# A change to a kernel

A Trainium2 kernel in raw Bass. Each change is traced through the code before it is run; then its result is given, and at the end why.

## The inputs

The reference program's inputs, by name, type and shape:

~~~text
x: float32 [4, 512, 512]
ctx_2048: float32 [4, 512, 512]
g_xattn: float32 [2]
g_ffn: float32 [2]
L0_xattn_w: float32 [512]
L0_xattn_u: float32 [512]
L0_ffn_w1: float32 [2048, 512]
L0_ffn_w2: float32 [2048, 512]
L0_ffn_w3: float32 [512, 2048]
L1_xattn_wq: float32 [512, 512]
L1_xattn_bq: float32 [512]
L1_xattn_wkv: float32 [1024, 512]
L1_xattn_bkv: float32 [1024]
L1_xattn_wp: float32 [512, 512]
L1_xattn_bp: float32 [512]
L1_ffn_gamma: float32 [512]
L1_ffn_W: float32 [512, 512]
~~~

## The kernel

This version passes the check below. Parts that the changes do not touch are left out, as marked.

~~~python
from contextlib import ExitStack
import concourse.bass as bass
from concourse import mybir
F32 = mybir.dt.float32
F16 = mybir.dt.float16
ALU = mybir.AluOpType
ACT = mybir.ActivationFunctionType
AX = mybir.AxisListType
P = 128
BATCH, SEQ, D = 4, 512, 512
TOK = BATCH * SEQ // P
TB = SEQ // P
# ... lines 13 to 18 left out
HEADS, DH = 16, 32
HG = P // DH
SCALE = DH ** -0.5
RND = 12582912.0
XUP = 1024.0
WUP = 256.0
LN_EPS = 1e-5
def up_to(eng, sem, value):
    if isinstance(value, int) and value <= 0:
        return
    eng.wait_ge(sem, value)
class Chain:
    def __init__(self, eng, sem):
        self.eng, self.sem, self.base, self.n = eng, sem, 0, 0
    def link(self, ins):
        ins.then_inc(self.sem, 1)
        self.n += 1
        self.eng.wait_ge(self.sem, self.base + self.n)
    def turn(self, per_turn, k):
        self.before, self.per_turn = self.base + self.n, per_turn
        self.base, self.n = self.before + per_turn * k, 0
# ... lines 40 to 42 left out
def flamingo_kernel(nc, x, ctx_2048, g_xattn, g_ffn, w, u, w1, w2, w3, wq, bq, wkv, bkv, wp, bp, gamma, wl, out):
    stack = ExitStack()
    with stack:
        def sb(name, shape, dt):
            return stack.enter_context(nc.sbuf_tensor(name, shape, dt))
        def sem(name):
            return stack.enter_context(nc.semaphore(name))
# ... lines 50 to 58 left out
        X = sb("X", [P, TOK, D], F32)
        WQT = sb("WQT", [P, DB, D], F16)
# ... lines 61 to 67 left out
        gam_all = sb("gam_all", [P, D], F32)
        swp_all = sb("swp_all", [P, D], F32)
        vec = sb("vec", [P, 64], F32)
        W_, U_, BQ, BK = vec[:, 0:4], vec[:, 4:8], vec[:, 8:12], vec[:, 12:16]
        TG = vec[:, 16:20]
        NWP, UP = vec[:, 20:24], vec[:, 24:28]
        DEC, US, UM = vec[:, 28:32], vec[:, 32:36], vec[:, 36:40]
        ABSM, SWQP, RWQP = vec[:, 40:48], vec[:, 48:56], vec[:, 56:64]
# ... lines 76 to 85 left out
        held = sb("held", [P, 4], F32)
        st1, mv1, rs1 = sb("st1", [P, TB, 6], F32), sb("mv1", [P, TB, 2], F32), sb("rs1", [P, TB], F32)
# ... lines 88 to 98 left out
        B = sb("B", [P, NB], F16)
# ... lines 100 to 110 left out
        CTX = part(TB * D, F32, "p (t d) -> p t d", t=TB)
        XN = part(TB * D, F32, "p (t d) -> p t d", t=TB)
# ... lines 113 to 121 left out
        YT = part(512, F32)
# ... lines 123 to 143 left out
        PR = [A[:, 16384 + 1024 * n:16384 + 1024 * (n + 1)].bitcast(F32) for n in range(8)]
        QALL = part(2 * DB * TOK * P, F16, "p (h k s) -> p h k s", h=2, k=DB)
        LX, LI = part(D, F32), part(D, F16)
        LT = part(D, F16, "p (k t) -> p k t", k=DB)
        SXB, DIAG = part(P, F32), part(P, F32)
        QF, QB = part(D, F32, "p (k t) -> p k t", k=DB), part(D, F32, "p (k t) -> p k t", k=DB)
        QM, QSC, QR = part(4, F32), part(4, F32), part(4, F32)
        VB = part(TB * D, F32, "p (t d) -> p t d", t=TB)
        NMX = part(16, F32, "p (t j) -> p t j", t=TB)
        NHL = part(32, F16, "p (t h j) -> p t h j", t=TB, h=2)
        CT = part(512, F16)
        OT, SM = part(512, F32), part(512, F32)
        RDEN = part(16, F32)
        sc3 = part(64, F32, "p (n t) -> p n t", t=TB)
        FV, FR, ZM, ZAM, ZR, ZSC = (sc3[:, n, 0:2] for n in range(6))
        OM, OSC, OR, OST = (part(TOK, F32) for _ in range(4))
        used[0] = 0
        OALL = part(TOK * D, F32, "p (t d) -> p t d", t=TOK)
# ... lines 162 to 167 left out
        Z = part(2 * D, F32, "p (t d) -> p t d", t=2)
# ... lines 169 to 172 left out
        bank = [stack.enter_context(nc.psum_tensor(f"bank{n}", [P, 512], F32)) for n in range(8)]
# ... lines 174 to 178 left out
        dve_step, act_step, pool_step = sem("dve_step"), sem("act_step"), sem("pool_step")
# ... lines 180 to 183 left out
        wl_sum, wl_mean_ps, swp_diag, swp_ps = sem("wl_sum"), sem("wl_mean_ps"), sem("swp_diag"), sem("swp_ps")
        small_turned, small_out_act, small_out_dve = sem("small_turned"), sem("small_out_act"), sem("small_out_dve")
        vT_ps, ctx_hi, ctx_vt, ctx_lo = sem("vT_ps"), sem("ctx_hi"), sem("ctx_vt"), sem("ctx_lo")
        xn_ready, kT_ps, exp_k, exp_f, e_ready = sem("xn_ready"), sem("kT_ps"), sem("exp_k"), sem("exp_f"), sem("e_ready")
        ev_ready, ue_ready, uev_ready, scans_done = sem("ev_ready"), sem("ue_ready"), sem("uev_ready"), sem("scans_done")
        ratio_ready, y_ready, yT_ps, mixed = sem("ratio_ready"), sem("y_ready"), sem("yT_ps"), sem("mixed")
        signs, abs_done, wT_ps, wT_out = sem("signs"), sem("abs_done"), sem("wT_ps"), sem("wT_out")
        key_ps, key_f, key_hi, key_lo, val_ps, val_sb = sem("key_ps"), sem("key_f"), sem("key_hi"), sem("key_lo"), sem("val_ps"), sem("val_sb")
        k_out, v_out = [sem("k_out0"), sem("k_out1")], [sem("v_out0"), sem("v_out1")]
        means_in, means_ps, ff_scales = sem("means_in"), sem("means_ps"), sem("ff_scales")
        st2, rstd2, xhl = sem("st2"), sem("rstd2"), sem("xhl")
        pxn_done, xt_done, xu_done, lx_done = sem("pxn_done"), sem("xt_done"), sem("xu_done"), sem("lx_done")
        xhi, xlo = sem("xhi"), sem("xlo")
        a_ps, b_ps, silu_done, h_done, t_done, u_done = sem("a_ps"), sem("b_ps"), sem("silu_done"), sem("h_done"), sem("t_done"), sem("u_done")
        d_done, hi_done, lo_done = sem("d_done"), sem("hi_done"), sem("lo_done")
        hT_in, xT_in = [sem(f"hT_in{j}") for j in range(FC)], [sem(f"xT_in{a}") for a in range(2)]
        down_ps, down_read, ff_done = sem("down_ps"), sem("down_read"), sem("ff_done")
        area_free = sem("area_free")
        st3, rstd3, qs3, rnd3, li3, diag3 = sem("st3"), sem("rstd3"), sem("qs3"), sem("rnd3"), sem("li3"), sem("diag3")
        lt_out, sx_ps, qp_ps, qb_ready = sem("lt_out"), sem("sx_ps"), sem("qp_ps"), sem("qb_ready")
        qf_ready, q_hi, q_lo = sem("qf_ready"), sem("q_hi"), sem("q_lo")
        kv_in, q_in = [sem(f"kv_in{g}") for g in range(DB)], [sem(f"q_in{g}") for g in range(DB)]
        ks_ones, row_ps, row_max, c_parts, c_ps, ct_ready, c_in = (
            sem("ks_ones"), sem("row_ps"), sem("row_max"), sem("c_parts"), sem("c_ps"), sem("ct_ready"), sem("c_in"))
        acc_done, sum_ps, x_biased = sem("acc_done"), sem("sum_ps"), sem("x_biased")
        st_ps, exp_done, pv_tile, ot_ready, sm_ready = sem("st_ps"), sem("exp_done"), sem("pv_tile"), sem("ot_ready"), sem("sm_ready")
        o_ps, s_ps, den_ready, o_norm = sem("o_ps"), sem("s_ps"), sem("den_ready"), sem("o_norm")
# ... lines 211 to 217 stand in the diff
                    + [(ints[n].rearrange("p k d -> p (k d)"), t, g) for n, t in enumerate((WQT, WPT, WLT)) for g in range(2)])
        bank_rows = lambda g: bank16[g % 4].rearrange("p (t k r) -> p k t r", t=2, k=DB)
        turned_rows = lambda g: T_GROUPS[g][1][:, :, 256 * T_GROUPS[g][2]:256 * T_GROUPS[g][2] + 256].rearrange(
            "p k (t r) -> p k t r", t=2)
        UNITS = TOK // 2
        LAG = 3
        def pipeline(eng, step):
            for s in range(LAG):
                step(s, lambda u: 0 <= u < UNITS)
            with eng.Fori(LAG, UNITS) as s:
                step(s, lambda u: True)
            for s in range(UNITS, UNITS + LAG):
                step(s, lambda u: 0 <= u < UNITS)
        def batches(eng, turn_):
            turn_(0, True, False)
            with eng.Fori(1, BATCH - 1) as b:
                turn_(b, False, False)
            turn_(BATCH - 1, False, True)
        def there(u):
            return not isinstance(u, int) or u >= 0
        def following(b, g):
            return (b, g + 1) if g < DB - 1 else (b + 1, 0)
        def x_turned(eng, k, a):
            eng.wait_ge(xT_in[a], (k + 1) * 16)
        def preceding(b, g):
            return (b, g - 1) if g else (b - 1, DB - 1)
        block = stack.enter_context(nc.Block())
        @block.sync
        def _(sp):
            for to, frm in ((vrows[0:4, :], by_block(w)), (vrows[4:8, :], by_block(u)), (vrows[8:12, :], by_block(bq)),
                            (vrows[12:16, :], by_block(bkv[0:D])),
                            (TG[:, 0:2], on_all(g_xattn, 2)), (TG[:, 2:4], on_all(g_ffn, 2)),
                            (bv_all[:, :], on_all(bkv[D:2 * D], D)), (bp_all[:, :], on_all(bp, D)),
                            (gam_all[:, :], on_all(gamma, D))):
                sp.dma_start(to, frm).then_inc(small_in, 16)
            sp.dma_start(wkv_raw.rearrange("p (k d) -> p k d", d=D), tiled(wkv)).then_inc(wkv_in, 16)
            sp.dma_start(X[:, 0:TB, :], x_rows[:, 0:TB, :]).then_inc(x_in[0], 16)
# ... lines 255 to 258 left out
            for b in range(1, BATCH):
                sp.dma_start(X[:, TB * b:TB * b + TB, :], x_rows[:, TB * b:TB * b + TB, :]).then_inc(x_in[b], 16)
# ... lines 261 to 324 left out
            def load_q(b, g):
# ... lines 326 to 328 left out
                for slot, part_ in ((0, 0), (1, 1), (2, 0)):
                    for j in range(HG):
                        sp.dma_start(QS[DH * slot:DH * slot + DH, HG * g + j, :],
                                     QALL[DH * j:DH * j + DH, part_, g, bass.ds(b * SEQ, SEQ)]
# ... lines 333 to 350 left out
            def store(s, live):
                if live(s - LAG):
                    u = s - LAG
                    sp.wait_ge(z_added, u + 1)
                    sp.dma_start(out_rows[:, bass.ds(u * 2, 2), :], X[:, bass.ds(u * 2, 2), :]).then_inc(out_done, 16)
            pipeline(sp, store)
            sp.wait_ge(out_done, 16 * UNITS)
        @block.gpsimd
        def _(pool):
            step = Chain(pool, pool_step)
            for t in (id32, id16):
                step.link(nc.gpsimd.memset(t[:, :], 0.0))
# ... lines 363 to 367 left out
            nc.gpsimd.memset(held[:, :], 0.0)
            step.link(nc.gpsimd.memset(half[:, :], -0.5))
            nc.gpsimd.iota(IOTA, pattern=[[1, SEQ]], base=0, channel_multiplier=0,
                           allow_small_or_imprecise_dtypes=True).then_inc(consts_set, 1)
            for b in range(BATCH):
                cols = slice(TB * b, TB * b + TB)
                pool.wait_ge(stats_ready, b + 1)
                step.link(nc.gpsimd.tensor_scalar(rs[:, cols], mv[:, cols, 1], 1.0, LN_EPS, ALU.mult, ALU.add))
                step.link(nc.gpsimd.tensor_tensor(rs[:, cols], rs[:, cols], half[:, cols], ALU.pow))
                step.link(nc.gpsimd.tensor_tensor(shift[:, cols], mv[:, cols, 0], rs[:, cols], ALU.mult))
                nc.gpsimd.tensor_scalar(shift[:, cols], shift[:, cols], -1.0, 0.0, ALU.mult, ALU.add).then_inc(rstd_ready, 1)
            pool.wait_ge(vec_act, 2)
            def low_context(b, k):
# ... lines 381 to 385 left out
                nc.gpsimd.tensor_tensor(CL[:, k, :], VT[:, k, :], CH[:, k, :], ALU.subtract).then_inc(ctx_lo, 1)
# ... lines 387 to 397 left out
            def mix(b, first, last):
                for k in range(DB):
# ... lines 400 to 414 left out
                    nc.gpsimd.tensor_tensor(KHL[k % 2][:, 1, :], KF, KHL[k % 2][:, 0, :],
                                            ALU.subtract).then_inc(key_lo, 1)
# ... lines 417 to 426 left out
            def prep(i):
                pool.wait_ge(st2, i + 1)
                step.link(nc.gpsimd.tensor_tensor(rs1[:, 0:1], mv1[:, 0, 1:2], eps[:, 0:1], ALU.add))
                step.link(nc.gpsimd.tensor_tensor(rs1[:, 0:1], rs1[:, 0:1], half[:, 0:1], ALU.pow))
                step.link(nc.gpsimd.tensor_tensor(nm1[:, 0:1], mv1[:, 0, 0:1], rs1[:, 0:1], ALU.mult))
                nc.gpsimd.tensor_tensor(sh1[:, 0:1], held[:, 1:2], nm1[:, 0:1], ALU.subtract).then_inc(rstd2, 1)
            def prep_lo(i):
                pool.wait_ge(xhl, i + 1)
                pool.wait_ge(xhi, i + 1)
                nc.gpsimd.tensor_tensor(PHL[:, 1, :], PD, PHL[:, 0, :], ALU.subtract).then_inc(xlo, 1)
            def lo_part(i, j):
# ... lines 438 to 441 left out
                nc.gpsimd.tensor_tensor(HLb[j][:, 1, :], Db[j % 2], HLb[j][:, 0, :], ALU.subtract).then_inc(lo_done, 1)
            def q_rstd(u):
                pool.wait_ge(st3, u + 1)
                step.link(nc.gpsimd.tensor_tensor(rs1[:, 1:2], mv1[:, 1, 1:2], eps[:, 0:1], ALU.add))
                step.link(nc.gpsimd.tensor_tensor(rs1[:, 1:2], rs1[:, 1:2], half[:, 0:1], ALU.pow))
                step.link(nc.gpsimd.tensor_tensor(nm1[:, 1:2], mv1[:, 1, 0:1], rs1[:, 1:2], ALU.mult))
                nc.gpsimd.tensor_tensor(sh1[:, 1:2], held[:, 1:2], nm1[:, 1:2], ALU.subtract).then_inc(rstd3, 1)
# ... lines 449 to 452 left out
            def q_low(u):
                pool.wait_ge(q_hi, u + 1)
                nc.gpsimd.tensor_tensor(held[:, 0:1], held[:, 1:2], held[:, 1:2], ALU.add)
                cols = bass.ds(u * P, P)
                nc.gpsimd.tensor_tensor(QALL[:, 1, :, cols], QB, QALL[:, 0, :, cols], ALU.subtract).then_inc(q_lo, 1)
# ... lines 458 to 478 left out
            with pool.Fori(2, TOK // 2 - 1) as k:
                step.turn(12, k - 2)
                tiles(k, False)
            step.turns_over(TOK // 2 - 3)
# ... lines 483 to 495 left out
            def add_weights(b, first, last):
                for g in range(DB):
                    n = b * DB + g
                    for t in (1, 2):
                        for j in range(HG):
# ... lines 501 to 505 left out
                            nc.gpsimd.tensor_tensor(ACC[j], PR[j] if t == 1 else ACC[j], PR[(HG * t + j) % 8],
                                                    ALU.add).then_inc(acc_done, 1)
                    rows = X[:, bass.ds(n, 1), :].rearrange("p a d -> p (a d)")
                    nc.gpsimd.tensor_tensor(rows, rows, bp_all[:, :], ALU.add).then_inc(x_biased, 1)
            batches(pool, add_weights)
            pool.wait_ge(x_biased, TOK)
            def out_step(s, live):
                if live(s - 2):
                    pool.wait_ge(st4, s - 1)
                    nc.gpsimd.tensor_tensor(FR, FV, half[:, 0:2], ALU.pow).then_inc(f_ready, 1)
                if live(s - 1):
                    u = s - 1
                    pool.wait_ge(ro_ready, u + 1)
                    on_both = lambda v: v[:, :].rearrange("p (a d) -> p a d", a=1).to_broadcast([P, 2, D])
                    nc.gpsimd.tensor_tensor(RO, RO, on_both(swp_all), ALU.mult).then_inc(ro_scaled, 1)
                    pool.wait_ge(ro_scaled, u + 1)
                    nc.gpsimd.tensor_tensor(held[:, 0:1], held[:, 1:2], held[:, 1:2], ALU.add)
                    rows = X[:, bass.ds(u * 2, 2), :]
                    nc.gpsimd.tensor_tensor(rows, rows, RO, ALU.add).then_inc(x3_ready, 1)
            pipeline(pool, out_step)
        @block.scalar
        def _(act):
            step = Chain(act, act_step)
            act.wait_ge(wkv_in, 16)
            nc.scalar.activation(wkv_hi, wkv_raw, ACT.Copy, scale=WUP).then_inc(wkv_hi_done, 1)
            act.wait_ge(vec_dve, 1)
            nc.scalar.activation(vec[:, 28:40], vec[:, 28:40], ACT.Exp).then_inc(vec_act, 1)
            nc.scalar.activation(TG, TG, ACT.Tanh).then_inc(vec_act, 1)
# ... lines 534 to 552 left out
            def normed(b):
                act.wait_ge(rstd_ready, BATCH)
                up_to(act, kT_ps, DB * b)
                for t in range(TB):
                    i = b * TB + t
                    last_ = nc.scalar.activation(XN[:, t, :], X[:, bass.ds(i, 1), :].rearrange("p a d -> p (a d)"),
                                                 ACT.Identity, bias=shift[:, bass.ds(i, 1)], scale=rs[:, bass.ds(i, 1)])
                last_.then_inc(xn_ready, 1)
            def exponentials(b, k):
# ... lines 562 to 565 left out
                nc.scalar.activation(FT, IOTA, ACT.Exp, scale=NWP[:, k:k + 1]).then_inc(exp_f, 1)
            def weights_out(b, k):
                s = b * DB + k
                act.wait_ge(wT_ps, s + 1)
                rows = bass.ds(s * P, P)
                nc.scalar.copy(W1T[:, :, rows], bank16[4][:, 0:512].rearrange("p (k r) -> p k r", k=DB))
                nc.scalar.copy(W2T[:, :, rows], bank16[4][:, 512:1024].rearrange("p (k r) -> p k r", k=DB))
                nc.scalar.copy(W3T[:, DB * k:DB * k + DB, bass.ds(b * P, P)],
                               bank16[5][:, 0:512].rearrange("p (k r) -> p k r", k=DB)).then_inc(wT_out, 1)
            def mix(b, first, last):
                for k in range(DB):
# ... lines 577 to 589 left out
                    nc.scalar.activation(KF, bank[6][:, :], ACT.Identity, bias=BK[:, k:k + 1],
                                         scale=1.0 / WUP).then_inc(key_f, 1)
# ... lines 592 to 602 left out
                    for n in range(3):
                        ins = nc.scalar.activation(JUNK, wst[k % 2][:, n, :], ACT.Abs,
                                                   accum_out=absw[:, n, bass.ds(s, 1)])
                        if n < 2:
                            step.link(ins)
# ... lines 608 to 614 left out
            with act.Fori(1, BATCH - 1) as b:
                step.turn(2 * DB, b - 1)
                mix(b, False, False)
            step.turns_over(BATCH - 2)
# ... lines 619 to 621 left out
            row = lambda i: X[:, bass.ds(i, 1), :].rearrange("p a d -> p (a d)")
            def prep_norm(i):
                act.wait_ge(rstd2, i + 1)
                up_to(act, xt_done, i)
                nc.scalar.activation(PXN, row(i), ACT.Identity, bias=sh1[:, 0:1], scale=rs1[:, 0:1]).then_inc(pxn_done, 1)
            def prep_round(i):
                act.wait_ge(xt_done, i + 1)
                nc.scalar.activation(PT, PT, ACT.Copy, bias=RND).then_inc(xu_done, 1)
# ... lines 630 to 632 left out
            def silu(c, q):
                act.wait_ge(a_ps, c + 1)
                up_to(act, h_done, c - 1)
                nc.scalar.activation(SAb[q], bank[q][:, :], ACT.Silu, scale=SA).then_inc(silu_done, 1)
            def round_up(c, q):
                act.wait_ge(t_done, c + 1)
                act.wait_ge(silu_done, c + 1)
                nc.scalar.activation(bank[q][:, :], Tb[q], ACT.Copy, bias=RND).then_inc(u_done, 1)
# ... lines 641 to 644 left out
            def q_norm(u):
                act.wait_ge(rstd3, u + 1)
                up_to(act, li3, u)
                nc.scalar.activation(LX, row(u), ACT.Identity, bias=sh1[:, 1:2], scale=rs1[:, 1:2]).then_inc(lx_done, 1)
            def q_round(u):
                act.wait_ge(qs3, u + 1)
                nc.scalar.activation(LX, LX, ACT.Copy, bias=RND, scale=QR[:, 0:1]).then_inc(rnd3, 1)
# ... lines 652 to 657 left out
            def q_bias(u):
                act.wait_ge(qf_ready, u + 1)
                up_to(act, q_lo, u)
                for k in range(DB):
                    last_ = nc.scalar.activation(QB[:, k, :], QF[:, k, :], ACT.Identity, bias=BQ[:, k:k + 1],
                                                 scale=SWQP[:, k:k + 1])
                last_.then_inc(qb_ready, 1)
                act.wait_ge(qb_ready, u + 1)
                nc.scalar.copy(QALL[:, 0, :, bass.ds(u * P, P)], QB).then_inc(q_hi, 1)
# ... lines 667 to 715 left out
                n = b * DB + g
                act.wait_ge(c_ps, n + 1)
                up_to(act, c_in, n * 32)
                nc.scalar.copy(CT[0:8, :], bank16[4][0:8, 0:512]).then_inc(ct_ready, 1)
            def ot_out(b, g):
                n = b * DB + g
                act.wait_ge(pv_tile, n * TB + TB)
                up_to(act, o_ps, n)
                nc.scalar.copy(OT, bank[6][:, :]).then_inc(ot_ready, 1)
            def attend(b, first, last):
                for g in range(DB):
                    n = b * DB + g
                    for t in range(TB):
                        if t == 0 and not (first and g == 0):
                            ot_out(*preceding(b, g))
                        up_to(act, pv_tile, n * TB + t - 1)
                        for j in range(HG):
                            if t == TB - 1 and j == 2 and not (last and g == DB - 1):
                                c_out(*following(b, g))
                            if t == 1:
                                up_to(act, sum_ps, n)
                            else:
                                up_to(act, acc_done, n * 8 + (j - 3 if t == 0 else j + 1))
                            act.wait_ge(st_ps, n * 16 + HG * t + j + 1)
                            nc.scalar.activation(PR[(HG * t + j) % 8], bank[2 + j % 2][:, :], ACT.Exp,
                                                 scale=SCALE).then_inc(exp_done, 1)
# ... lines 742 to 753 stand in the diff
                    for t in range(2):
# ... lines 755 to 760 stand in the diff
                    nc.scalar.copy(ZT.rearrange("p n t -> p (n t)"), bank16[5]).then_inc(zt_out, 1)
                if live(s):
# ... lines 763 to 775 stand in the diff
            pe.wait_ge(consts_set, 4)
            pe.wait_ge(small_in, 16 * NSMALL)
            turn(bank[6][:, 0:4 * DB], vrows[:, :], id32[0:4 * DB, 0:4 * DB]).then_inc(vec_ps, 1)
            for g, (src, _, n) in enumerate(T_GROUPS):
                if g == 0:
                    pe.wait_ge(wkv_hi_done, 1)
                if g == 4:
                    pe.wait_ge(wkv_lo_done, 1)
                if g in (8, 10, 12):
                    pe.wait_ge(ints_done, g // 2 - 3)
                if g >= 4:
                    pe.wait_ge(small_out_act if g % 2 == 0 else small_out_dve, (g - 4) // 2 + 1)
                if g == 12:
                    pass
                rows = src.rearrange("p (t k d) -> p t k d", k=DB, d=P)
                for t in range(2):
                    for k in range(DB):
                        last = turn(bank16[g % 4][:, (DB * t + k) * P:(DB * t + k + 1) * P], rows[:, 2 * n + t, k, :],
                                    id16[:, :])
                last.then_inc(small_turned, 1)
                if g == 7:
                    pe.wait_ge(wl_sum, 1)
                    pe.wait_ge(vec_dve, 1)
                    mm(bank[6][:, 0:1], ones[:, :], PART[:, 3:4], start=True, stop=True).then_inc(wl_mean_ps, 1)
            pe.wait_ge(swp_diag, 1)
            mm(bank[7][:, :], ones[:, :], T32[:, 2, :], start=True, stop=True).then_inc(swp_ps, 1)
            pe.wait_ge(small_out_act, 8)
            pe.wait_ge(small_out_dve, 7)
            def key_turn(b, k):
# ... lines 805 to 808 left out
                for t in range(TB):
                    last_ = turn(bank[0][:, t * P:t * P + P], XN[:, t, k * P:k * P + P], id32[:, :])
                last_.then_inc(kT_ps, 1)
            def context_turn(b):
# ... lines 813 to 816 left out
                for k in range(DB):
# ... lines 818 to 820 left out
                    for t in range(TB):
                        last_ = turn(bank[1 + k % 2][:, t * P:t * P + P], CTX[:, t, k * P:k * P + P], id32[:, :])
                    last_.then_inc(vT_ps, 1)
            def y_turn(s):
                pe.wait_ge(y_ready, s + 1)
                up_to(pe, mixed, s)
                for t in range(TB):
                    last_ = turn(bank[3][:, t * P:t * P + P], YT[:, t * P:t * P + P], id32[:, :])
                last_.then_inc(yT_ps, 1)
            parts = [(p, j) for p in range(3) for j in range(DB)]
            operands = ((WKVH, CH), (WKVL, CH), (WKVH, CL))
            def mix(b, first, last):
                for k in range(DB):
# ... lines 834 to 841 left out
                    for p, j in parts:
# ... lines 843 to 845 left out
                        last_ = mm(bank[6][:, :], wt[:, j, k * P:k * P + P], cx[:, j, :],
                                   start=(p == 0 and j == 0), stop=(p == 2 and j == DB - 1))
                    last_.then_inc(key_ps, 1)
# ... lines 849 to 851 left out
                    for p, j in parts:
                        wt, cx = operands[p]
                        last_ = mm(bank[7][:, :], cx[:, j, k * P:k * P + P], wt[:, j, D:2 * D],
                                   start=(p == 0 and j == 0), stop=(p == 2 and j == DB - 1))
                    last_.then_inc(val_ps, 1)
# ... lines 857 to 860 left out
                    for n in range(3):
                        for j in range(DB):
                            q = DB * n + j
                            last_ = turn(bank16[4 + q // 8][:, q % 8 * P:q % 8 * P + P], wsg[:, n, j * P:j * P + P],
                                         id16[:, :])
                    last_.then_inc(wT_ps, 1)
# ... lines 867 to 894 left out
            def q_turn(u):
                pe.wait_ge(li3, u + 1)
                up_to(pe, lt_out, u)
                for k in range(DB):
                    turn(bank16[4][:, k * P:k * P + P], LI[:, k * P:k * P + P], id16[:, :])
                pe.wait_ge(diag3, u + 1)
                mm(bank[4][:, D // 2:D // 2 + P], ones[:, :], DIAG, start=True, stop=True).then_inc(sx_ps, 1)
            def q_project(u):
                pe.wait_ge(lt_out, u + 1)
                up_to(pe, qf_ready, u)
                for k in range(DB):
                    for j in range(DB):
                        last_ = mm(bank[7][:, k * P:k * P + P], WQT[:, j, k * P:k * P + P], LT[:, j, :],
                                   start=(j == 0), stop=(j == DB - 1))
                last_.then_inc(qp_ps, 1)
# ... lines 910 to 945 left out
            def c_turn(b, g):
# ... lines 947 to 949 left out
                for t in range(TB):
                    last_ = turn(bank16[4][0:8, t * P:t * P + P], NHL[:, t, :, :].rearrange("p h j -> p (h j)"), id16[:, :])
                last_.then_inc(c_ps, 1)
# ... lines 953 to 959 left out
            def weigh(b, g, t):
# ... lines 961 to 964 left out
                for j in range(HG):
                    last_ = mm(bank[6][DH * j:DH * j + DH, :], VB[:, t, (HG * g + j) * DH:(HG * g + j + 1) * DH],
                               PR[(HG * t + j) % 8], start=(t == 0), stop=(t == TB - 1))
                last_.then_inc(pv_tile, 1)
            def sum_weights(b, g):
# ... lines 970 to 974 left out
                for j in range(HG):
                    last_ = mm(bank[7][DH * j:DH * j + DH, :], ones[:, 0:DH], PR[HG * (TB - 1) % 8 + j], start=False, stop=True)
                last_.then_inc(sum_ps, 1)
            def o_turn(b, g):
# ... lines 979 to 981 left out
                for t in range(TB):
                    last_ = turn(bank[5][:, t * P:t * P + P], OT[:, t * P:t * P + P], id32[:, :])
                last_.then_inc(o_ps, 1)
            def sum_turn(b, g, final=False):
# ... lines 986 to 988 left out
                for t in range(TB):
                    last_ = turn(bank[4][:, t * P:t * P + P], SM[:, t * P:t * P + P], id32[:, :])
                last_.then_inc(s_ps, 1)
# ... lines 992 to 1033 left out
            def turn_pair(to, src, done):
                for t in range(2):
                    for k in range(DB):
                        last_ = turn(to[:, (DB * t + k) * P:(DB * t + k + 1) * P], src[:, t, k * P:k * P + P], id16[:, :])
                last_.then_inc(done, 1)
            def project(first_bank, src, wt, done):
                for t in range(2):
                    for k in range(DB):
                        last_ = mm(bank[first_bank + t][:, :], src[:, DB * t + k, :], wt[:, k, :],
                                   start=(k == 0), stop=(k == DB - 1))
                last_.then_inc(done, 1)
            def out_step(s, live):
                if live(s - 3):
                    u = s - 3
                    pe.wait_ge(zi_ready, u + 1)
                    up_to(pe, zt_out, u)
                    turn_pair(bank16[5], ZI, zi_ps)
                if live(s):
                    pe.wait_ge(oi_ready, s + 1)
                    up_to(pe, oit_out, s)
                    turn_pair(bank16[4], OI, oi_ps)
                if live(s - 3):
                    pe.wait_ge(zt_out, u + 1)
                    up_to(pe, z_added, u)
                    project(2, ZT, WLT, z_ps)
                if live(s):
                    pe.wait_ge(oit_out, s + 1)
                    up_to(pe, ro_ready, s)
                    project(0, OIT, WPT, w_ps)
            pipeline(pe, out_step)
        @block.vector
        def _(dve):
            step = Chain(dve, dve_step)
            link = step.link
            ts, tt, stt = nc.vector.tensor_scalar, nc.vector.tensor_tensor, nc.vector.scalar_tensor_tensor
            reduce, recip = nc.vector.tensor_reduce, nc.vector.reciprocal
# ... lines 1070 to 1072 left out
            link(ts(NWP, W_, 0.0, -1.0, ALU.max, ALU.mult))
            link(tt(UP, U_, NWP, ALU.subtract))
            ts(DEC, W_, 0.0, None, ALU.min)
            ts(US, UP, 0.0, -1.0, ALU.max, ALU.mult)
            ts(UM, UP, 0.0, None, ALU.min).then_inc(vec_dve, 1)
            def stats(i):
                nc.vector.bn_stats(st[:, bass.ds(i, 1), :], X[:, bass.ds(i, 1), :])
            dve.wait_ge(wkv_hi_done, 1)
            stt(wkv_lo, wkv_raw, WUP, wkv_hi, ALU.mult, ALU.subtract).then_inc(wkv_lo_done, 1)
            for b in range(1):
                dve.wait_ge(x_in[b], 16)
                for t in range(TB):
                    last = nc.vector.bn_stats(st[:, TB * b + t, :], X[:, TB * b + t, :])
# ... lines 1086 to 1095 left out
            reduce(ABSM[:, 0:4], wq_raw, AX.X, ALU.max, apply_absolute_value=True)
            link(reduce(ABSM[:, 4:8], wp_raw, AX.X, ALU.max, apply_absolute_value=True))
            link(ts(SWQP, ABSM, 1.0 / 127.0, 1e-8, ALU.mult, ALU.max))
            link(recip(RWQP, SWQP))
            for n, raw in enumerate((wq_raw, wp_raw)):
                for k in range(DB):
                    last = ts(raw[:, k, :], raw[:, k, :], RWQP[:, 4 * n + k:4 * n + k + 1], RND, ALU.mult, ALU.add)
                link(last)
                ts(ints[n], raw, RND, 127.0, ALU.subtract, ALU.min).then_inc(ints_done, 1)
# ... lines 1105 to 1107 left out
            link(ts(LSC, bank[6][:, 0:1], 1.0 / (D * D), 1e-5, ALU.mult, ALU.add))
            link(recip(WS, LSC))
            dve.wait_ge(wl_sum, 1)
            link(ts(wl_raw, wl_raw, WS, RND, ALU.mult, ALU.add))
            link(ts(wl_raw, wl_raw, RND, -1.0, ALU.subtract, ALU.max))
            ts(ints[2], wl_raw, 1.0, None, ALU.min).then_inc(ints_done, 1)
            dve.wait_ge(consts_set, 4)
            diag = T32[:, 2, :].rearrange("p (k r) -> p k r", k=DB)
            for k in range(DB):
                last = ts(diag[:, k, :], id32[:, :], SWQP[:, 4 + k:5 + k], None, ALU.mult)
            last.then_inc(swp_diag, 1)
            for b in range(1, BATCH):
                dve.wait_ge(x_in[b], 16)
                for t in range(TB):
                    last = nc.vector.bn_stats(st[:, TB * b + t, :], X[:, TB * b + t, :])
# ... lines 1123 to 1132 left out
            def residual(b, k):
                dve.wait_ge(yT_ps, b * DB + k + 1)
                rows = X[:, bass.ds(b * TB, TB), k * P:k * P + P]
                stt(rows, bank[3][:, :].rearrange("p (t c) -> p t c", t=TB), TG[:, 0:1], rows,
                    ALU.mult, ALU.add).then_inc(mixed, 1)
            def mix(b, first, last):
                for k in range(DB):
# ... lines 1140 to 1143 left out
                    tt(EV, E[k % 2], VT[:, k, :], ALU.mult).then_inc(ev_ready, 1)
                    nc.vector.tensor_tensor_scan(SUMW, DEC[:, k:k + 1].to_broadcast([P, SEQ]), E[k % 2], 0.0,
                                                 ALU.mult, ALU.add)
                    dve.wait_ge(ev_ready, s + 1)
                    nc.vector.tensor_tensor_scan(SUMV, DEC[:, k:k + 1].to_broadcast([P, SEQ]), EV, 0.0,
                                                 ALU.mult, ALU.add).then_inc(scans_done, 1)
                    dve.wait_ge(scans_done, s + 1)
                    dve.wait_ge(ue_ready, s + 1)
                    stt(UE[k % 2][:, 1:SEQ], SUMW[:, 0:SEQ - 1], US[:, k:k + 1], UE[k % 2][:, 1:SEQ], ALU.mult, ALU.add)
                    dve.wait_ge(uev_ready, s + 1)
                    stt(UEV[:, 1:SEQ], SUMV[:, 0:SEQ - 1], US[:, k:k + 1], UEV[:, 1:SEQ], ALU.mult, ALU.add)
                    nc.vector.memset(UE[k % 2][:, 0:1], 1.0)
                    link(nc.vector.tensor_copy(UEV[:, 0:1], VT[:, k, 0:1]))
                    recip(UE[k % 2], UE[k % 2]).then_inc(ratio_ready, 1)
# ... lines 1158 to 1164 left out
                    stt(VO[k % 2], bank[7][:, :], 1.0 / WUP, bv_all[:, :], ALU.mult, ALU.add).then_inc(val_sb, 1)
            mix(0, True, False)
            with dve.Fori(1, BATCH - 1) as b:
                step.turn(DB, b - 1)
                mix(b, False, False)
            step.turns_over(BATCH - 2)
            mix(BATCH - 1, False, True)
            residual(BATCH - 1, DB - 1)
            link(tt(bp_all[:, :], bp_all[:, :], TG[:, 1:2].to_broadcast([P, D]), ALU.mult))
            dve.wait_ge(abs_done, DB * BATCH)
            reduce(PART[:, 0:3], absw[:, :, :], AX.X, ALU.add).then_inc(means_in, 1)
            dve.wait_ge(means_ps, 1)
            link(ts(MEAN[:, 0:3], bank[7][:, 0:3], 1.0 / (FF * D), 1e-30, ALU.mult, ALU.max))
            link(tt(C3, MEAN[:, 0:1], MEAN[:, 1:2], ALU.mult))
            link(ts(TMPS, C3, 8.0, None, ALU.mult))
            link(recip(EPSH, TMPS))
            link(ts(EPSH, EPSH, LN_EPS / 127.0, None, ALU.mult))
            link(tt(C3, TMPS, MEAN[:, 2:3], ALU.mult))
            link(tt(C3, C3, TG[:, 2:3], ALU.mult))
            link(ts(TMPS, MEAN[:, 0:1], 8.0 * XUP, None, ALU.mult))
            link(recip(C2, TMPS))
            link(ts(SA, MEAN[:, 0:1], 1.0 / XUP, None, ALU.mult))
# ... lines 1187 to 1192 left out
            link(ts(TMPS, MEAN[:, 0:1], 1.0, None, ALU.mult))
            ts(TMPS, MEAN[:, 0:1], 1.0, None, ALU.mult).then_inc(ff_scales, 1)
# ... lines 1195 to 1197 left out
            def prep_stats(i):
                nc.vector.memset(held[:, 3:4], 0.0)
                link(nc.vector.bn_stats(st1[:, 0, :], X[:, bass.ds(i, 1), :].rearrange("p a d -> p (a d)")))
                nc.vector.memset(held[:, 2:3], 0.0)
                nc.vector.bn_aggr(mv1[:, 0, :], st1[:, 0, :]).then_inc(st2, 1)
            def prep_max(i):
                dve.wait_ge(pxn_done, i + 1)
                link(reduce(gsm[:, 4, :], grouped(PXN), AX.X, ALU.max, apply_absolute_value=True))
                link(ts(gsm[:, 5, :], gsm[:, 4, :], 1.0 / 127.0, LN_EPS / 127.0, ALU.mult, ALU.max))
                link(recip(gsm[:, 6, :], gsm[:, 5, :]))
                ts(gsm[:, 7, :], gsm[:, 5, :], XUP, None, ALU.mult)
            def prep_quant(i):
                tt(grouped(PT), grouped(PXN), spread(6), ALU.mult).then_inc(xt_done, 1)
            def prep_scaled(i):
                dve.wait_ge(xu_done, i + 1)
                up_to(dve, xlo, i)
                stt(grouped(PD), grouped(PT), RND, spread(7), ALU.subtract, ALU.mult).then_inc(xhl, 1)
            def hidden(c, q):
# ... lines 1216 to 1219 left out
                stt(H, H, C2, SAb[q], ALU.mult, ALU.mult).then_inc(h_done, 1)
                dve.wait_ge(h_done, c + 1)
                link(reduce(gsm[:, 0, :], grouped(H), AX.X, ALU.max, apply_absolute_value=True))
                link(ts(gsm[:, 1, :], gsm[:, 0, :], 1.0 / 127.0, EPSH, ALU.mult, ALU.max))
                link(recip(gsm[:, 2, :], gsm[:, 1, :]))
                tt(grouped(Tb[q]), grouped(H), spread(2), ALU.mult).then_inc(t_done, 1)
            def scaled(c, q):
                dve.wait_ge(u_done, c + 1)
                up_to(dve, lo_done, c - 1)
                stt(grouped(Db[q]), grouped(bank[q][:, :]), RND, spread(1), ALU.subtract, ALU.mult).then_inc(d_done, 1)
            def residual(i, q):
# ... lines 1231 to 1234 left out
                rows = X[:, bass.ds(i, 1), :].rearrange("p a d -> p (a d)")
                stt(rows, bank[5 + q][:, :], C3, rows, ALU.mult, ALU.add).then_inc(down_read, 1)
            def q_stats(u):
                dve.wait_ge(down_read, u + 1)
                nc.vector.memset(held[:, 3:4], 0.0)
                link(nc.vector.bn_stats(st1[:, 1, :], X[:, bass.ds(u, 1), :].rearrange("p a d -> p (a d)")))
                nc.vector.memset(held[:, 2:3], 0.0)
                nc.vector.bn_aggr(mv1[:, 1, :], st1[:, 1, :]).then_inc(st3, 1)
            def q_max(u):
                dve.wait_ge(lx_done, u + 1)
                up_to(dve, diag3, u)
                link(reduce(QM[:, 0:1], LX, AX.X, ALU.max, apply_absolute_value=True))
                link(ts(QSC[:, 0:1], QM[:, 0:1], 1.0 / 127.0, 1e-8, ALU.mult, ALU.max))
                recip(QR[:, 0:1], QSC[:, 0:1]).then_inc(qs3, 1)
            def q_ints(u):
                dve.wait_ge(rnd3, u + 1)
                up_to(dve, sx_ps, u)
                ts(LI, LX, RND, 127.0, ALU.subtract, ALU.min).then_inc(li3, 1)
            def q_full(u):
                dve.wait_ge(qp_ps, u + 1)
                up_to(dve, q_hi, u)
                tt(QF, bank[7][:, :].rearrange("p (k t) -> p k t", k=DB),
# ... lines 1257 to 1291 left out
            with dve.Fori(2, TOK // 2 - 1) as k:
                step.turn(38, k - 2)
                tiles(k, False, False)
            step.turns_over(TOK // 2 - 3)
# ... lines 1296 to 1305 left out
            link(ts(LSC, LSC, 1.0 / 127.0, None, ALU.mult))
            ts(LSC, LSC, TG[:, 3:4], None, ALU.mult).then_inc(area_free, 1)
# ... lines 1308 to 1312 left out
            def maxima(b, g, n):
# ... lines 1314 to 1316 left out
                reduce(NMX[:, t, j:j + 1], bank[n % 2][:, :], AX.X, ALU.max, negate=True).then_inc(row_max, 1)
            def max_parts(b, g):
# ... lines 1319 to 1321 left out
                tt(NHL[:, :, 1, :], NMX, NHL[:, :, 0, :], ALU.subtract).then_inc(c_parts, 1)
# ... lines 1323 to 1327 left out
            def invert_sums(b, g):
# ... lines 1329 to 1331 left out
                recip(RDEN, bank[4][:, 0:512:DH]).then_inc(den_ready, 1)
            def normalize(b, g):
# ... lines 1334 to 1336 left out
                tt(OALL[:, bass.ds(b * TB, TB), g * P:g * P + P].rearrange("p t (j e) -> p t j e", j=HG),
                   bank[5][:, :].rearrange("p (t j e) -> p t j e", t=TB, j=HG),
                   RDEN.rearrange("p (t j e) -> p t j e", t=TB, e=1).to_broadcast([P, TB, HG, DH]),
                   ALU.mult).then_inc(o_norm, 1)
            def attend(b, first, last):
                for g in range(DB):
                    opening, closing = first and g == 0, last and g == DB - 1
                    for n in range(16):
                        if not closing:
                            maxima(*following(b, g), n)
                        if n == 5 and not opening:
                            sums_out(*preceding(b, g))
                        if n == 12 and not opening:
                            invert_sums(*preceding(b, g))
                    if not closing:
                        max_parts(*following(b, g))
                    if not opening:
                        normalize(*preceding(b, g))
                    if not first:
                        if g == 0:
                            dve.wait_ge(o_norm, b * DB)
                        i = (b - 1) * TB + g
                        reduce(OM[:, bass.ds(i, 1)], OALL[:, bass.ds(i, 1), :], AX.X, ALU.max, apply_absolute_value=True)
            for n in range(16):
                maxima(0, 0, n)
            max_parts(0, 0)
            attend(0, True, False)
            with dve.Fori(1, BATCH - 1) as b:
                step.turn(DB, b - 1)
# ... lines 1366 to 1379 stand in the diff
                dve.wait_ge(o_rounded, u + 1)
                up_to(dve, oi_ps, u)
                ts(OI, pair(OALL, u), RND, 127.0, ALU.subtract, ALU.min).then_inc(oi_ready, 1)
            def z_stats(u):
                dve.wait_ge(x3_ready, u + 1)
                nc.vector.memset(held[:, 3:4], 0.0)
                for t in range(2):
                    last_ = nc.vector.bn_stats(st1[:, t, :], row(u, t))
                link(last_)
                nc.vector.memset(held[:, 2:3], 0.0)
                for t in range(2):
                    last_ = nc.vector.bn_aggr(mv1[:, t, :], st1[:, t, :])
                link(last_)
                ts(FV, mv1[:, 0:2, 1], 1.0 + 1e-6, 1e-6 * LN_EPS, ALU.mult, ALU.add).then_inc(st4, 1)
# ... lines 1394 to 1407 stand in the diff
                ts(ZI, Z, RND, 127.0, ALU.subtract, ALU.min).then_inc(zi_ready, 1)
            def z_add(u):
                dve.wait_ge(z_ps, u + 1)
                for t in range(2):
                    last_ = stt(row(u, t), bank[2 + t][:, :], ZSC[:, t:t + 1], row(u, t), ALU.mult, ALU.add)
                last_.then_inc(z_added, 1)
            def out_step(s, live):
                if live(s - 2):
                    z_stats(s - 2)
                if live(s - 3):
                    z_ints(s - 3)
                if live(s):
                    o_ints(s)
                if live(s - 2):
                    z_scales(s - 2)
                if live(s - 3):
                    z_add(s - 3)
                if live(s - 2):
                    up_to(dve, z_added, s - 2)
                    link(ts(ZSC, ZAM, LSC, None, ALU.mult))
# ... lines 1428 to 1434 stand in the diff
                out_step(s, lambda u: 0 <= u < UNITS)
_INS = ['x', 'ctx_2048', 'g_xattn', 'g_ffn', 'L0_xattn_w', 'L0_xattn_u', 'L0_ffn_w1', 'L0_ffn_w2', 'L0_ffn_w3',
        'L1_xattn_wq', 'L1_xattn_bq', 'L1_xattn_wkv', 'L1_xattn_bkv', 'L1_xattn_wp', 'L1_xattn_bp', 'L1_ffn_gamma',
        'L1_ffn_W']
def kernel(**inputs):
    import numpy as _np
    import concourse.bacc as _bacc
    from concourse import mybir as _mybir
    from concourse.bass_utils import run_bass_kernel_spmd as _run
    nc = _bacc.Bacc("TRN2", target_bir_lowering=False, num_devices=1)
    arrays, args = {}, []
    for name in _INS:
        a = _np.ascontiguousarray(inputs[name])
        arrays[f"in_{name}_dram"] = a
        args.append(nc.dram_tensor(f"in_{name}_dram", a.shape, _mybir.dt.from_np(a.dtype), kind="ExternalInput").ap())
    out = nc.dram_tensor("out_0_dram", (BATCH, SEQ, D), F32, kind="ExternalOutput").ap()
    flamingo_kernel(nc, *args, out)
    r = _run(nc, [arrays], core_ids=[0])
    return r.results[0]["out_0_dram"]
~~~

## The check

Each version is built for the chip and then run in the instruction-level simulator with its race detector on. The run must end, and the outputs must be finite and agree with the reference within bounds. A version can fail by a data race, a semaphore race, a deadlock, NaN or inf, wrong values, a read of memory that it has not written, or a refusal by the build. The simulator fills memory that was never written with NaN and refuses most reads of bytes that still belong to an earlier tile.

## Change 1, to the kernel above

~~~diff
--- before.py
+++ after.py
@@ -211,7 +211,7 @@
         osc_ready, o_rounded, oi_ready, oi_ps, oit_out = sem("osc_ready"), sem("o_rounded"), sem("oi_ready"), sem("oi_ps"), sem("oit_out")
         w_ps, ro_ready, ro_scaled, x3_ready, st4, f_ready = sem("w_ps"), sem("ro_ready"), sem("ro_scaled"), sem("x3_ready"), sem("st4"), sem("f_ready")
         zs_ready, z_rounded, zi_ready, zi_ps, zt_out = sem("zs_ready"), sem("z_rounded"), sem("zi_ready"), sem("zi_ps"), sem("zt_out")
-        z_ps, z_added = sem("z_ps"), sem("z_added")
+        z_ps, z_added, centred = sem("z_ps"), sem("z_added"), sem("centred")
         out_done = sem("out_done")
         NSMALL = 9
         T_GROUPS = ([(wkv_hi, WKVH, g) for g in range(4)] + [(wkv_lo, WKVL, g) for g in range(4)]
@@ -742,12 +742,12 @@
             c_out(0, 0)
             batches(act, attend)
             ot_out(BATCH - 1, DB - 1)
+            def o_round(u):
+                for t in range(2):
+                    row = OALL[:, bass.ds(u * 2 + t, 1), :].rearrange("p a d -> p (a d)")
+                    last = nc.scalar.activation(row, row, ACT.Copy, bias=RND, scale=OR[:, bass.ds(u * 2 + t, 1)])
+                last.then_inc(o_rounded, 1)
             def out_step(s, live):
-                if live(s):
-                    for t in range(2):
-                        row = OALL[:, bass.ds(s * 2 + t, 1), :].rearrange("p a d -> p (a d)")
-                        last = nc.scalar.activation(row, row, ACT.Copy, bias=RND, scale=OR[:, bass.ds(s * 2 + t, 1)])
-                    last.then_inc(o_rounded, 1)
                 if live(s - 1):
                     act.wait_ge(w_ps, s)
                     up_to(act, x3_ready, s - 1)
@@ -755,6 +755,13 @@
                         last = nc.scalar.activation(RO[:, t, :], bank[t][:, :], ACT.Copy,
                                                     scale=OST[:, bass.ds((s - 1) * 2 + t, 1)])
                     last.then_inc(ro_ready, 1)
+                if live(s - 2):
+                    act.wait_ge(st4, s - 1)
+                    up_to(act, zs_ready, s - 2)
+                    for t in range(2):
+                        row = X[:, bass.ds((s - 2) * 2 + t, 1), :].rearrange("p a d -> p (a d)")
+                        last = nc.scalar.activation(bank[6 + t][:, :], row, ACT.Identity, bias=mv1[:, t, 0:1], scale=-1.0)
+                    last.then_inc(centred, 1)
                 if live(s - 3):
                     act.wait_ge(zi_ps, s - 2)
                     up_to(act, z_ps, s - 3)
@@ -763,13 +770,17 @@
                     act.wait_ge(oi_ps, s + 1)
                     up_to(act, w_ps, s)
                     nc.scalar.copy(OIT.rearrange("p n t -> p (n t)"), bank16[4]).then_inc(oit_out, 1)
+                if live(s + 1):
+                    o_round(s + 1)
                 if live(s - 2):
                     act.wait_ge(zs_ready, s - 1)
                     for t in range(2):
                         last = nc.scalar.activation(Z[:, t, :], Z[:, t, :], ACT.Copy, bias=RND, scale=ZR[:, t:t + 1])
                     last.then_inc(z_rounded, 1)
             act.wait_ge(osc_ready, 1)
-            pipeline(act, out_step)
+            o_round(0)
+            for s in range(UNITS + LAG):
+                out_step(s, lambda u: 0 <= u < UNITS)
         @block.tensor
         def _(pe):
             mm, turn = nc.tensor.matmul, nc.tensor.transpose
@@ -1366,14 +1377,19 @@
                 attend(b, False, False)
             step.turns_over(BATCH - 2)
             attend(BATCH - 1, False, True)
+            def scales(n, m):
+                link(ts(OSC[:, n:m], OM[:, n:m], 1.0 / 127.0, 1e-8, ALU.mult, ALU.max))
+                link(recip(OR[:, n:m], OSC[:, n:m]))
+                ts(OST[:, n:m], OSC[:, n:m], TG[:, 1:2], None, ALU.mult).then_inc(osc_ready, 1)
+            scales(0, TOK - TB)
             sums_out(BATCH - 1, DB - 1)
             invert_sums(BATCH - 1, DB - 1)
             normalize(BATCH - 1, DB - 1)
             dve.wait_ge(o_norm, DB * BATCH)
-            link(reduce(OM[:, TOK - TB:TOK], OALL[:, TOK - TB:TOK, :], AX.X, ALU.max, apply_absolute_value=True))
-            link(ts(OSC, OM, 1.0 / 127.0, 1e-8, ALU.mult, ALU.max))
-            link(recip(OR, OSC))
-            ts(OST, OSC, TG[:, 1:2], None, ALU.mult).then_inc(osc_ready, 1)
+            for t in range(TOK - TB, TOK):
+                last_ = reduce(OM[:, t:t + 1], OALL[:, t:t + 1, :], AX.X, ALU.max, apply_absolute_value=True)
+            link(last_)
+            scales(TOK - TB, TOK)
             pair = lambda a, u: a[:, bass.ds(u * 2, 2), :]
             row = lambda u, t: flat(X[:, bass.ds(u * 2 + t, 1), :])
             def o_ints(u):
@@ -1394,14 +1410,16 @@
             def z_scales(u):
                 dve.wait_ge(f_ready, u + 1)
                 up_to(dve, zi_ready, u)
+                dve.wait_ge(centred, u + 1)
                 for t in range(2):
-                    last_ = stt(Z[:, t, :], row(u, t), mv1[:, t, 0:1], gam_all[:, :], ALU.subtract, ALU.mult)
+                    last_ = tt(Z[:, t, :], bank[6 + t][:, :], gam_all[:, :], ALU.mult)
                 link(last_)
                 link(reduce(ZM, Z, AX.X, ALU.max, apply_absolute_value=True))
-                link(tt(ZAM, ZM, FR, ALU.mult))
-                link(ts(ZAM, ZAM, 1e-5, None, ALU.add))
+                for t in range(2):
+                    last_ = ts(ZAM[:, t:t + 1], ZM[:, t:t + 1], FR[:, t:t + 1], 1e-5, ALU.mult, ALU.add)
+                link(last_)
                 link(recip(ZR, ZAM))
-                stt(ZR, ZR, 127.0, FR, ALU.mult, ALU.mult).then_inc(zs_ready, 1)
+                stt(ZR, ZR, -127.0, FR, ALU.mult, ALU.mult).then_inc(zs_ready, 1)
             def z_ints(u):
                 dve.wait_ge(z_rounded, u + 1)
                 up_to(dve, zi_ps, u)
@@ -1428,7 +1446,7 @@
             for s in range(LAG):
                 out_step(s, lambda u: 0 <= u < UNITS)
             with dve.Fori(LAG, UNITS) as s:
-                step.turn(8, s - LAG)
+                step.turn(7, s - LAG)
                 out_step(s, lambda u: True)
             step.turns_over(UNITS - LAG)
             for s in range(UNITS, UNITS + LAG):
~~~

### Trace

1. The hunks in order.
 - Semaphores: `centred` is new.
 - ScalarE rounding: it moves into `o_round(u)` over OALL tiles 2u and 2u+1, with scale OR. `o_round(0)` runs first, then `o_round(s + 1)` inside step s.
 - ScalarE centring: a new block writes banks 6 and 7 from X and `mv1[:, t, 0:1]` and increments `centred`.
 - ScalarE loop: it becomes a Python range over UNITS + LAG = 11 steps.
 - VectorE scales: `scales(0, 12)` is placed right after `attend(BATCH - 1, False, True)`, and `scales(12, 16)` after the last reduces. `osc_ready` now rises twice.
 - `z_scales`: it waits on `centred`, reads banks 6 and 7, fuses the ZAM arithmetic and flips the sign to -127.
 - Chain: `step.turn` goes from 8 to 7.

2. Chain count. The old `z_scales` had links on the stt pair, the reduce, the tt, the ts and the recip, so 5. The new one has the tt pair, the reduce, the ts pair and the recip, so 4. `z_stats` has 2 and `out_step` ends with one on ZSC. The total is 8 before and 7 after, which matches `step.turn(7, s - LAG)`. The links outside the loop are counted by `self.n` as the Python runs.

3. Arithmetic. ScalarE writes -x + mean, and VectorE multiplies it by gamma, so Z is the negative of the old Z. ZM uses the absolute value. ZR is -127 * FR / ZAM, so the sign returns before rounding. ZAM is ZM * FR + 1e-5 as before, with FR a [P, 1] pointer scalar per tile. The values agree.

4. Can ScalarE overwrite banks 6 and 7 too early? For u = s - 2 it waits `up_to(act, zs_ready, s - 2)`, which is zs_ready >= u. That means `z_scales(u - 1)` has finished reading. At u = 0 the guard is empty, but `act.wait_ge(st4, s - 1)` asks st4 >= 1, later than all attention work on VectorE. ScalarE's own last read of bank 6 is `ot_out(3, 3)`, and its data was already waited for. TensorE's final phase uses banks 0 to 5 only: `project(0, ...)`, `project(2, ...)` and `bank16[4]`, `bank16[5]`. VectorE reads 6 and 7 after centred >= u + 1. The operands are fp32, one PSUM input per instruction, so they are legal.

5. mv1 and X in the new read. `z_stats(u)` increments st4 after mv1 is linked, and ScalarE waits for it. The next overwrite of mv1 is in `z_stats(u + 1)`, after `z_scales(u)` waited centred >= u + 1. `z_add(u)` writes row X one step later, also after that wait. Both close.

6. Does the pipeline still turn? At s = 2 ScalarE needs st4 >= 1. VectorE issues `z_stats(0)` first in its step 2, needing x3_ready >= 1, which GpSimd gives in its step 1 from ro_ready >= 1, set by ScalarE in step 1. At s = 5, `z_ints(2)` needs z_rounded >= 3 from ScalarE step 4, and `o_ints(5)` needs o_rounded >= 6 from `o_round(5)` in ScalarE step 4. At s = 10, ScalarE needs zi_ps >= 8, which follows `z_ints(7)` in VectorE step 10. No cycle appears.

7. The second half of OR. ScalarE waits only osc_ready >= 1, yet `o_round(6)` reads OR[:, 12:14]. That call is in s = 5, after `act.wait_ge(oi_ps, s + 1)`, that is oi_ps >= 6. This needs oi_ready >= 6, and every `o_ints` is issued after `scales(12, 16)`, whose `link(recip(...))` waited for OR. Tiles 12 to 15 of OALL were waited for by `dve.wait_ge(o_norm, DB * BATCH)` before. This closes, and so does OR[:, 0:12] through the first `osc_ready`.

8. The inputs of `scales(0, 12)`: who writes OM[:, 0:12], and what waits for it? In `attend(3, False, True)` the reduces are at i = (3 - 1) * 4 + g = 8, 9, 10, 11. For g = 3 the VectorE order is:
 - `sums_out(3, 2)` at n = 5 and `invert_sums(3, 2)` at n = 12;
 - no `maxima` or `max_parts`, because `closing` is true;
 - `normalize(3, 2)`, ending in `.then_inc(o_norm, 1)`;
 - `reduce(OM[:, bass.ds(i, 1)], ...)` with i = 11, which has no `then_inc` and no `link`.
 The function ends there. The next VectorE instruction is `ts(OSC[:, n:m], OM[:, n:m], 1.0 / 127.0, 1e-8, ALU.mult, ALU.max)` with n = 0 and m = 12, which reads OM[:, 11].

9. Could something order the two? The `link` in `scales` stands on the reader, so its wait comes after the read. The `o_norm` increment of `normalize(3, 2)` precedes the reduce and cannot vouch for it, and no line waits on it here anyway. No instruction, printed or omitted, stands between `attend(BATCH - 1, False, True)` and `scales(0, TOK - TB)`, only the definition of `scales`, and the tail of `attend` is printed whole.

10. Was the same gap present before? The old code ran `sums_out`, `invert_sums`, `normalize(3, 3)` and then `dve.wait_ge(o_norm, DB * BATCH)`. The 16th increment of o_norm comes from a VectorE instruction issued after the reduce of tile 11, so its completion covered that reduce. The old ts on OM stood behind this wait. The change moved the reader in front of it.

11. Is program order on VectorE enough? The Trainium skill's VectorE page, on perf modes, says that the drain does not make a read after a write on the same engine safe, and that a [P, 1] result of a reduce consumed at once by the next instruction as a scalar was read stale. The form here is a tensor input, but the rule stated for a read after a write is the same, and there is no intervening instruction. The kernel follows that rule elsewhere, as with `link(reduce(ZM, ...))` before ZM is read.

12. The remaining place: `for t in range(TOK - TB, TOK)` writes OM[:, 12:16], and `link(last_)` waits for the last reduce before `scales(12, 16)`. Completion follows queue order here, since ScalarE/VectorE queues are strict FIFO per the Trainium skill's PSUM page. It closes.

13. Weighing. The banks, semaphore levels, chain count and signs hold. The one fault is the unordered write of OM[:, 11] by the last reduce in `attend` and its read by the first instruction of `scales(0, 12)`. It lies in straight-line code, so it is met on every schedule and before the final pipeline starts. The forecast is a data race on OM in SBUF.

Verdict before the run: it fails with a data race (chance of passing: 4 in 100).

### Result

The version failed with a data race.

~~~text
RaceCondition: Single-core race (core 0)
READ(B) without proper synchronization with prior op WRITE(B) which is DVE instruction #1294, but this READ is only synchronized with DVE instructions through #1292.
Prior Instruction I-10725 : DVE TensorReduce out=[dt.float32@B_set+24263:[[25600, 128], [1, 1]]] in=[dt.float32@B_set+5632:[[25600, 128], [512, 1], [1, 512]]] op=AluOpType.max axis=AxisListType.X apply_absolute_value=True 
Current Instruction I-10726 : DVE TensorScalarPtr out=[dt.float32@B_set+24268:[[25600, 128], [1, 12]]] in=[dt.float32@B_set+24252:[[25600, 128], [1, 12]], 0.007874015748031496, 0.00000001] op0=AluOpType.mult reverse0=False op1=AluOpType.max reverse1=False apply_transpose=False is_tensor_scalar_addr=False is_scalar_tensor_tensor=False is_tensor_tensor_scan=False negate_second_output=False  update:S[dve_step]++1
~~~

## Trying a fix

Step 8 found this fault. DVE instruction #1294, the reduce of tile 11 into `OM` at the end of `attend(BATCH - 1, False, True)`, has no increment. The 12-column `ts` of `scales(0, TOK - TB)` reads its result, synchronized only through #1292. The repair must supply a completion wait between them.

~~~diff
--- before.py
+++ after.py
@@ -1368,5 +1368,7 @@
                             dve.wait_ge(o_norm, b * DB)
                         i = (b - 1) * TB + g
-                        reduce(OM[:, bass.ds(i, 1)], OALL[:, bass.ds(i, 1), :], AX.X, ALU.max, apply_absolute_value=True)
+                        last_ = reduce(OM[:, bass.ds(i, 1)], OALL[:, bass.ds(i, 1), :], AX.X, ALU.max, apply_absolute_value=True)
+                        if closing:
+                            link(last_)
             for n in range(16):
                 maxima(0, 0, n)
~~~

The last reduce increments `dve_step` and VectorE waits for it before reading `OM[:, 0:12]`; the earlier reduces complete before it. `closing` is true only in the call after the loop, so `step.turn(DB, b - 1)` keeps its count and the extra link enters `self.n` before the final pipeline. The remaining risk is a second fault in the new bank 6 and 7 handoff or in ScalarE's unrolled steps, which the early stop may have hidden; the trace found those closed. Chance of passing: 90 in 100.

The patched version passed the check.

The run confirms that the link on the tile 11 reduce closes the race and that no further fault stops the version in the simulator; the patched version was not run on a chip. The patch cures the fault: VectorE waits for the write just before its reader, in one straight-line call. It keeps the whole change, including the early scales and the separate rounding.

## Why change 1 failed

The rule is from the Trainium skill's VectorE page: neither program order nor the automatic `DRAIN` after each op makes a same-engine read after a write safe. Between these two instructions a wait that covers the write, or an explicit drain, must come.

Before the change, `dve.wait_ge(o_norm, DB * BATCH)` and the linked reduce of the last tiles stood there.

A chip would be exposed too: the page measured stale reads between consecutive VectorE instructions, for a [P, 1] scalar and for a tile's tail. This exact tensor form is not run.

The trace in hindsight. Steps 8 and 9 decided it, and they hold. Step 10 correctly names what the old order supplied, and step 11 the rule.

Step 7 closed the second half of OR through oi_ps >= 6. The patched version adds no second wait on `osc_ready` and passes, so the simulator accepts that ordering. It also keeps the rest of the change, so the doubts in steps 2 to 6 on chain count, banks 6 and 7, mv1 and deadlock are settled for the simulator.

To carry over. When a reader is moved up past a wait on VectorE, check that an explicit drain still stands before the read, or a wait that covers the last write of its input, through an increment of that write or of a later VectorE compute instruction; a link on the reader comes too late.
